# A change to a kernel

A Trainium2 kernel in raw Bass. Each change is traced through the code before it is run; then its result is given, and at the end why.

## The inputs

From the reference program:

~~~python
kernel_name = 'mk_vit_tower_d1_tok_img1024_r4_3a5fec'
~~~

The reference program's inputs, by name, type and shape:

~~~text
x: float32 [32, 3, 96, 96]
L0_tok_W_lin: float32 [256, 768]
L0_tok_b_lin: float32 [256]
L0_tok_class_token: float32 [1, 1, 256]
L0_tok_position_embeddings: float32 [1, 37, 256]
L0_attn_Wq: float32 [256, 256]
L0_attn_Wk: float32 [256, 256]
L0_attn_Wv: float32 [256, 256]
L0_attn_Wc: float32 [256, 256]
L0_ffn_w1: float32 [1024, 256]
L0_ffn_conv_w: float32 [1024, 1, 3]
L0_ffn_conv_b: float32 [1024]
L0_ffn_w2: float32 [256, 1024]
~~~

## The kernel

This version passes the check below. Parts that the changes do not touch are left out, as marked.

~~~python
import concourse.bass as bass
from concourse import mybir
from contextlib import ExitStack
def vit_tower(nc: bass.Bass, x, w_lin, b_lin, cls, pos, wq, wk, wv, wc, w1, conv_w, conv_b, w2, out):
    fp32 = mybir.dt.float32
    fp32r = mybir.dt.float32r
    bf16 = mybir.dt.bfloat16
    ALU = mybir.AluOpType
    ACT = mybir.ActivationFunctionType
    AX = mybir.AxisListType
    P = 128
    B, C, H, W = x.shape
    D, F = w_lin.shape
    HID = w1.shape[0]
    PS = 16
    HP, WP = H // PS, W // PS
    L = HP * WP + 1
    KF = F // P
    KD = D // P
    KH = HID // P
    HB = 16
    NHALF = B // HB
    TI = P // L
    SIZES = [8, 9, 9, 6]
    assert sum(SIZES) == B
    G = len(SIZES)
    FIRST = [sum(SIZES[:g]) for g in range(G)]
    T = [n * L for n in SIZES]
    TILES = [[(i * L, min(TI, n - i) * L) for i in range(0, n, TI)] for n in SIZES]
    NT = [len(tiles) for tiles in TILES]
    DONE = [sum(NT[:g]) for g in range(G + 1)]
    TM, NTM = max(T), max(NT)
    R = TI * L
    EPS_LN, EPS_K, EPS_Q = 1e-5, 1e-6, 1e-5
    ROUND = 1.5 * 2.0 ** 23
    QMAX = 127.0
    BANK = 512
    NPAIR = 4
    BY_POOL = (1, 3)
    def tiles(name, g):
        return [(name + "01", g)] + [(name + "2", g)] * (NT[g] > 2)
    def step_uses(g):
        f, e = g - 1, g - 2
        up, down, nxt = f >= 0, e >= 0, g + 1 < G
        use = [("v", g)] + (tiles("f2_", g - 3) if g >= 3 else []) + [("q", g)]
        use += [("emb01", g + 1)] * (nxt and g > 0) + [("xqT", f)] * up + [("w2T",)] * (g == 1)
        use += [("scale", e)] * down + [("x", 1, k) for k in range(KF)] * (g == 0)
        use += [("emb2", g + 1)] * (nxt and NT[min(g + 1, G - 1)] > 2)
        use += [("w1T",)] * (g == 0) + [("f1", f, i) for i in range(KH // 2 - 1)] * up + tiles("wc", g)
        use += [("f1", f, KH // 2 - 1)] * up + (tiles("f2_", e) if g == G - 1 else [])
        return use + [("hnT", g + 1), ("k", g + 1)] * nxt
    ring = [("lin", 0), ("lin", 1)] + [("x", 0, k) for k in range(KF)]
    ring += tiles("emb", 0) + [("emb01", 1), ("wsum",), ("hnT", 0), ("k", 0)]
    ring += [u for g in range(G) for u in step_uses(g)]
    ring += [("xqT", G - 1)] + [("f1", G - 1, i) for i in range(KH // 2)]
    ring += [("scale", G - 2), ("scale", G - 1)] + tiles("f2_", G - 2) + tiles("f2_", G - 1)
    pair_of = {key: n % NPAIR for n, key in enumerate(ring)}
    before = {key: ring[n - NPAIR] for n, key in enumerate(ring) if n >= NPAIR}
    with ExitStack() as ctx:
        def sb(name, shape, dt=fp32):
            return ctx.enter_context(nc.sbuf_tensor(name, shape, dt))
        def channels(name, k, dt=fp32, at=None, pitch=None):
            flat = sb(name, [P, k * TM], dt)[:, :] if at is None else at.bitcast(dt)
            if pitch:
                return lambda g: flat[:, :k * pitch].rearrange("p (k t) -> p k t", k=k)[:, :, :T[g]]
            return lambda g: flat[:, :k * T[g]].rearrange("p (k t) -> p k t", k=k)
        def sem(name):
            return ctx.enter_context(nc.semaphore(name))
        x_flat = sb("x_flat", [P, C * PS * W])
        x_sb = x_flat[:HB * HP, :].rearrange("p (c m) -> p c m", c=C)
        x_r = sb("x_r", [HB * HP, C, WP, PS * PS])
        lin_sb = sb("lin_sb", [P, KD, F])
        linT = sb("linT", [P, KF, D])
        wq_sb, wk_sb, wv_sb, wc_sb = (sb(n, [P, KD, D]) for n in ("wq_sb", "wk_sb", "wv_sb", "wc_sb"))
        w1q = sb("w1q", [P, KH, D], bf16)
        w2q = sb("w2q", [P, KD, HID], bf16)
        w1T = sb("w1T", [P, KD, KH, P], fp32r)
        w2T = sb("w2T", [P, KH, D], bf16)
        cw_sb = sb("cw_sb", [P, KH, 3])
        cb_sb = sb("cb_sb", [P, KH])
        pos_sb = sb("pos_sb", [R, D])
        add_sb = sb("add_sb", [R, D])
        ident = sb("ident", [P, P])
        ident_b = sb("ident_b", [P, P], bf16)
        ones = sb("ones", [P, P])
        image_start = sb("image_start", [P, KD * TM])
        minus_half = sb("minus_half", [P, NTM])
        round_sb = sb("round_sb", [P, 1])
        unround_sb = sb("unround_sb", [P, 1])
        warm = sb("warm", [P, 1])
        busy = sb("busy", [P, 2 * P], bf16)
        wabs = sb("wabs", [P, 2])
        wmean = sb("wmean", [P, 2])
        wscale = sb("wscale", [P, 2])
        wstep = sb("wstep", [P, 2])
        xT = sb("xT", [P, KF, B * L])
        h1 = sb("h1", [R, 2, NTM, D])
        h2_all = sb("h2", [P, 3, NTM, D])
        h2 = h2_all[:R]
        o_sb = sb("o_sb", [R, 2, NTM, D])
        stats = sb("stats", [R, NTM, 6])
        mv = sb("mv", [R, NTM, 2])
        var1 = sb("var1", [R, NTM])
        nmean1 = sb("nmean1", [R, NTM])
        rstd1 = sb("rstd1", [R, NTM])
        hn = sb("hn", [R, NTM, D])
        hnT = channels("hnT", KD)
        k_sb = channels("k_sb", KD)
        kv_sb = channels("kv_sb", KD)
        ksum = channels("ksum", KD)
        kvsum = channels("kvsum", KD)
        krec = channels("krec", KD)
        mix = channels("mix", KD, fp32, x_flat[:, :KD * TM])
        tq = channels("tq", KD)
        o_t = channels("o_t", KD, fp32, x_flat[:, KD * TM:2 * KD * TM])
        stats2 = sb("stats2", [R, NTM, 6])
        mv2 = sb("mv2", [R, NTM, 2])
        var2 = sb("var2", [R, NTM])
        nmean2 = sb("nmean2", [R, NTM])
        rstd2 = sb("rstd2", [R, NTM])
        cen = sb("cen", [R, NTM, D])
        cmax = sb("cmax", [R, NTM])
        amax1 = sb("amax1", [R, NTM])
        step1 = sb("step1", [R, NTM])
        inv1 = sb("inv1", [R, NTM])
        fac1 = sb("fac1", [R, NTM])
        qr = sb("qr", [R, NTM, D])
        xq = sb("xq", [R, NTM, D])
        even = [t + t % 2 for t in T]
        xq_parts = [sb(name, [P, KD * max(even)], fp32r) for name in ("xq_hi", "xq_lo")]
        hi_padded, lo_padded = (
            lambda g, flat=flat: flat[:, :KD * even[g]].rearrange("p (k t) -> p k t", k=KD) for flat in xq_parts)
        xq_hi, xq_lo = (lambda g, part=part: part(g)[:, :, :T[g]] for part in (hi_padded, lo_padded))
        y_flat = sb("y", [P, KH * TM])
        y = channels("y", KH, fp32, y_flat[:, :], TM)
        act_h = channels("act_h", KH, fp32, x_flat[:, 2 * KD * TM:(2 * KD + KH) * TM], TM)
        hmax = sb("hmax", [P, TM])
        hmax_a = kv_sb(SIZES.index(max(SIZES)))[:, 0, :]
        amax2 = sb("amax2", [R, NTM])
        amc2 = sb("amc2", [R, NTM])
        inv2 = sb("inv2", [R, NTM])
        step2 = sb("step2", [R, 2, NTM])
        s_rep = sb("s_rep", [R, NTM, P])
        s_row = sb("s_row", [P, TM])
        z_flat = sb("z", [P, KH * TM])
        z = channels("z", KH, fp32, z_flat[:, :], TM)
        w1_sb = z_flat[:, :KH * D]
        w2_sb = y_flat[:, :KD * HID]
        q2 = channels("q2", KH, bf16, pitch=TM)
        spare = xT[:, :, :].rearrange("p k t -> p (k t)")
        last = [spare[:, i * KH * TM:(i + 1) * KH * TM] for i in range(2)] + [spare[:, 2 * KH * TM:2 * KH * TM + KH * TM // 2]]
        act_of, z_of, q2_of = ([buf(g) for g in range(G - 1)] + [channels("", KH, dt, at)(G - 1)] for buf, dt, at in (
            (act_h, fp32, last[0]), (z, fp32, last[1]), (q2, bf16, last[2])))
        pairs = [ctx.enter_context(nc.psum_tensor(f"pair{i}", [P, 2, BANK], fp32)) for i in range(NPAIR)]
        def pair(key):
            return pairs[pair_of[key]]
# ... lines 157 to 164 left out
        w1r_d, w2r_d, w1q_ok, w2q_ok, w1T_ps, w1T_ok, w2T_ps, w2T_ok = (sem(n) for n in (
            "w1r_d", "w2r_d", "w1q_ok", "w2q_ok", "w1T_ps", "w1T_ok", "w2T_ps", "w2T_ok"))
        x_ps, emb_ps, hnT_ps, k_ps, v_ps, q_ps, wc_ps, xqT_ps, f1_ps, max_ps, row_ps, f2_ps = (sem(n) for n in (
            "x_ps", "emb_ps", "hnT_ps", "k_ps", "v_ps", "q_ps", "wc_ps", "xqT_ps", "f1_ps", "max_ps", "row_ps",
            "f2_ps"))
        patches_ok, xT_ok, h1_ok, st1_ok, mv1_ok, var1_ok, rstd1_ok, hn_ok, hnT_ok = (sem(n) for n in (
            "patches_ok", "xT_ok", "h1_ok", "st1_ok", "mv1_ok", "var1_ok", "rstd1_ok", "hn_ok", "hnT_ok"))
        k_ok, kv_ok, keps_ok, ksum_ok, kvsum_ok, krec_ok, mix_ok, tq_ok, o_ok = (sem(n) for n in (
            "k_ok", "kv_ok", "keps_ok", "ksum_ok", "kvsum_ok", "krec_ok", "mix_ok", "tq_ok", "o_ok"))
# ... lines 174 to 176 left out
        qr_ok, xq_ok, hi_ok, lo_ok = (sem(n) for n in ("qr_ok", "xq_ok", "hi_ok", "lo_ok"))
        tap1_ok, tap0_ok, conv_ok, silu_ok, hmax_ok, am2_ok, amc2_ok, inv2_ok, step2_ok, rep_ok, row_ok = (
            sem(n) for n in ("tap1_ok", "tap0_ok", "conv_ok", "silu_ok", "hmax_ok", "am2_ok", "amc2_ok", "inv2_ok",
                             "step2_ok", "rep_ok", "row_ok"))
        z_ok, q2_ok, out_ok, mv_init = sem("z_ok"), sem("q2_ok"), sem("out_ok"), sem("mv_init")
        nm1_ok = sem("nm1_ok")
        xTv_ok = sem("xTv_ok")
        busy_ok = sem("busy_ok")
        tap2_ok, tap2_added, zv_ok, regrouped, gate_ok, hmaxh_ok, down_ok, last_ok = (
            sem(n) for n in (
            "tap2_ok", "tap2_added", "zv_ok", "regrouped", "gate_ok", "hmaxh_ok", "down_ok", "last_ok"))
        def roots1(g):
            return DONE[2] + g - 1
        def emptied(key):
            what, n = key[0], (key[1] if len(key) > 1 else 0)
            two, all_ = DONE[n] + min(2, NT[n]), DONE[n + 1]
            return {
                "lin": (lin_ok, n + 1), "x": (xT_ok, n * KF + key[-1] + 1 if what == "x" else 0),
                "emb01": (h1_ok, two), "emb2": (h1_ok, all_), "hnT": (hnT_ok, n + 1),
                "k": (k_ok, n + 1), "v": (kv_ok, n + 1), "q": (tq_ok, n + 1),
                "wc01": (h2_ok, two), "wc2": (h2_ok, all_), "xqT": (lo_ok, n + 1),
                "wsum": (wmean_d, 1), "w1T": (w1T_ok, 1), "w2T": (w2T_ok, 1),
                "f1": (conv_ok, n * (KH // 2) + key[-1] + 1 if what == "f1" else 0), "scale": (row_ok, n + 1),
                "f2_01": (down_ok, two), "f2_2": (down_ok, all_),
            }[what]
        def by_pool(f, i):
            return i in BY_POOL and (f, i) < (G - 2, 1)
        def own_taps(f, i):
            return 2 * sum(not by_pool(a, b) for a in range(f + 1) for b in range(KH // 2) if (a, b) < (f, i))
        def by_dve(f):
            return KH // 4 if f == G - 1 else 0
# ... lines 208 to 212 left out
        def _(sp):
            def load_x(half):
                for c in range(C):
                    if half >= 1:
                        sp.wait_ge(patches_ok, (half - 1) * C + c + 1)
                    sp.dma_start(x_sb[:, c, :], x_v[c, half * HB:(half + 1) * HB]).then_inc(x_in[half][c], 16)
            sp.dma_start(lin_sb[:, :, :], w_lin.rearrange("(k p) f -> p k f", p=P)).then_inc(lin_in, 16)
            load_x(0)
            for w_sb, w in ((wk_sb, wk), (wv_sb, wv), (wq_sb, wq)):
# ... lines 222 to 225 left out
            sp.dma_start(wc_sb[:, :, :], wc.rearrange("(k p) e -> p k e", p=P)).then_inc(wc_in, 16)
            sp.dma_start(cw_sb[:, :, :], conv_w.rearrange("(p j) o k -> p j (o k)", j=KH)).then_inc(conv_in, 16)
            sp.dma_start(cb_sb[:, :], conv_b.rearrange("(p j) -> p j", j=KH)).then_inc(conv_in, 16)
            load_x(1)
# ... lines 230 to 244 left out
        def _(pool):
# ... lines 246 to 253 left out
            nc.gpsimd.memset(round_sb[:, :], ROUND)
            nc.gpsimd.memset(unround_sb[:, :], -ROUND)
            nc.gpsimd.memset(minus_half[:, :], -0.5).then_inc(small_ok, 1)
            nc.gpsimd.memset(image_start[:, :], 1.0).then_inc(start_z, 1)
            pool.wait_ge(start_z, 1)
            nc.gpsimd.memset(image_start[:, :].rearrange("p (i l) -> p i l", l=L)[:, :, 0], 0.0).then_inc(start_ok, 1)
            pool.wait_ge(pos_in, 16 * TI)
            pool.wait_ge(bias_in, 16 * TI)
            pool.wait_ge(cls_in, 32)
            nc.gpsimd.tensor_tensor(pos_sb[:, :], pos_sb[:, :], add_sb[:, :], ALU.add).then_inc(pos_ok, 1)
            def inv_root_tile(g, j):
                pool.wait_ge(var1_ok, DONE[g] + j + 1)
                nc.gpsimd.tensor_tensor(rstd1[:, j:j + 1], var1[:, j:j + 1], minus_half[:R, j:j + 1],
                                        ALU.pow).then_inc(rstd1_ok, 1)
            def normalise_tile(g, j):
                n = TILES[g][j][1]
                pool.wait_ge(nm1_ok, 1)
                pool.wait_ge(rstd1_ok, DONE[g] + j + 1)
                nc.gpsimd.tensor_scalar(hn[:n, j, :], h1[:n, g % 2, j, :], nmean1[:n, j:j + 1], rstd1[:n, j:j + 1],
                                        ALU.add, ALU.mult).then_inc(hn_ok, 1)
            def inv_root(var, rstd, var_ok, rstd_ok, g):
                pool.wait_ge(var_ok, roots1(g) if var is var1 else g + 1)
                nc.gpsimd.tensor_tensor(rstd[:, :], var[:, :], minus_half[:R, :], ALU.pow).then_inc(rstd_ok, 1)
            def regroup(half):
                for c in range(C):
                    pool.wait_ge(x_in[half][c], 16)
                    pool.wait_ge(x_ps, (half - 1) * KF + (c + 1) * KF // C)
                    nc.gpsimd.tensor_scalar(x_r[:, c, :, :].rearrange("r w (p q) -> r w p q", q=PS),
                                            x_sb[:, c, :].rearrange("r (p w q) -> r w p q", p=PS, q=PS), 1.0, 1.0,
                                            ALU.mult, ALU.mult).then_inc(regrouped, 1)
            def normalise(g):
                if g >= 1:
                    pool.wait_ge(hnT_ps, g)
                pool.wait_ge(rstd1_ok, roots1(g))
                for j, (t0, n) in enumerate(TILES[g]):
                    nc.gpsimd.tensor_scalar(hn[:n, j, :], h1[:n, g % 2, j, :], nmean1[:n, j:j + 1],
                                            rstd1[:n, j:j + 1], ALU.add, ALU.mult).then_inc(hn_ok, 1)
            def centre(g):
                if g >= 1:
                    pool.wait_ge(qr_ok, DONE[g])
                pool.wait_ge(var2_ok, g + 1)
                for j, (t0, n) in enumerate(TILES[g]):
                    nc.gpsimd.tensor_scalar(cen[:n, j, :], h2[:n, g % 3, j, :], nmean2[:n, j:j + 1], 1.0, ALU.add,
                                            ALU.mult).then_inc(cen_ok, 1)
            def gate(g):
                pool.wait_ge(tq_ok, g + 1)
                nc.gpsimd.tensor_scalar(tq(g), tq(g), 1.0, 1.0, ALU.add, ALU.mult).then_inc(gate_ok, 1)
                pool.wait_ge(gate_ok, g + 1)
                pool.wait_ge(kvsum_ok, g + 1)
                if g >= 1:
                    pool.wait_ge(o_ok, g)
                nc.gpsimd.tensor_tensor(mix(g), kvsum(g), tq(g), ALU.mult).then_inc(mix_ok, 1)
            def round_tokens(g):
                if g >= 1:
                    pool.wait_ge(xqT_ps, g)
                pool.wait_ge(fac1_ok, g + 1)
                for j, (t0, n) in enumerate(TILES[g]):
                    pool.wait_ge(qr_ok, DONE[g] + j + 1)
                    nc.gpsimd.tensor_scalar(xq[:n, j, :], qr[:n, j, :], -ROUND, step1[:n, j:j + 1], ALU.add,
                                            ALU.mult).then_inc(xq_ok, 1)
            def add_last_tap(f, i):
                pool.wait_ge(conv_ok, f * (KH // 2) + i + 1)
                yv, uv = (t[:, 2 * i:2 * i + 2, :].rearrange("p k (i l) -> p k i l", l=L)[:, :, :, :L - 1]
                          for t in (y(f), act_of[f]))
                nc.gpsimd.tensor_tensor(yv, yv, uv, ALU.add).then_inc(tap2_added, 1)
            def add_residual(f):
                for j, (t0, n) in enumerate(TILES[f]):
                    pool.wait_ge(down_ok, DONE[f] + j + 1)
                    nc.gpsimd.tensor_tensor(o_sb[:n, f % 2, j, :], o_sb[:n, f % 2, j, :], h2[:n, f % 3, j, :],
                                            ALU.add).then_inc(out_ok, 1)
            def scale_hidden(f):
                pool.wait_ge(row_ok, f + 1)
                for i in range(by_dve(f), KH // 2):
                    if 1 <= f < G - 1:
                        pool.wait_ge(q2_ok, KH // 2 * (f - 1) + i + 1)
                    nc.gpsimd.tensor_tensor(z_of[f][:, 2 * i:2 * i + 2, :], act_of[f][:, 2 * i:2 * i + 2, :],
                                            s_row[:, :T[f]].unsqueeze(1).to_broadcast([P, 2, T[f]]),
                                            ALU.mult).then_inc(z_ok, 1)
            pool.wait_ge(small_ok, 1)
            for j in range(NT[0]):
                inv_root_tile(0, j)
            for j in range(NT[1] - 1):
                inv_root_tile(1, j)
            regroup(1)
            for g in range(G):
                f, e = g - 1, g - 2
                if f >= 0:
                    round_tokens(f)
                gate(g)
                if g == 0:
                    inv_root_tile(1, NT[1] - 1)
                    normalise_tile(1, NT[1] - 1)
                if e >= 0:
                    scale_hidden(e)
                if 0 < g < G - 1:
                    inv_root(var1, rstd1, var1_ok, rstd1_ok, g + 1)
                    normalise(g + 1)
                if g < G - 1:
                    if f >= 0:
                        for i in BY_POOL:
                            add_last_tap(f, i)
                    centre(g)
                    inv_root(var2, rstd2, var2_ok, rstd2_ok, g)
                    if e >= 0:
                        add_residual(e)
            centre(G - 1)
            inv_root(var2, rstd2, var2_ok, rstd2_ok, G - 1)
            round_tokens(G - 1)
            add_residual(G - 3)
            scale_hidden(G - 2)
            scale_hidden(G - 1)
            add_residual(G - 2)
        @block.tensor
        def _(pe):
            def take(key):
                if key in before:
                    pe.wait_ge(*emptied(before[key]))
                    if before[key][0] == "x":
                        pe.wait_ge(xTv_ok, before[key][1] * KF + before[key][2] + 1)
                return pair(key)
            def keep_busy(ps, n):
                for _ in range(n):
                    nc.tensor.matmul(ps[:, 1, :2 * P], busy[:, :P], busy[:, :], start=True, stop=True)
            def transpose_lin():
                pe.wait_ge(busy_ok, 1)
                keep_busy(pair(("lin", 0)), 22)
                pe.wait_ge(ident_ok, 1)
                pe.wait_ge(lin_in, 16)
                for n in range(2):
                    ps = take(("lin", n))
                    for k in range(4 * n, min(4 * n + 4, KF)):
                        for d in range(KD):
                            at = (k % 2) * D + d * P
                            last = nc.tensor.transpose(ps[:, (k % 4) // 2, at:at + P], lin_sb[:, d, k * P:(k + 1) * P],
                                                       ident[:, :])
                    last.then_inc(lin_ps, 1)
            def transpose_x(half):
                for k in range(KF):
                    c, f0 = k // 2, (k % 2) * P
                    ps = take(("x", half, k))
                    if half == 0 and k % 2 == 0:
                        keep_busy(ps, (18, 8, 12)[c])
                    pe.wait_ge(regrouped if half else patches_ok, c + 1)
                    n = HB * HP
                    for wp in range(WP):
                        at = (wp % 3) * n
                        last = nc.tensor.transpose(ps[:, wp // 3, at:at + n], x_r[:, c, wp, f0:f0 + P], ident[:n, :n])
                    last.then_inc(x_ps, 1)
            def embed(g, j):
                t0, n = TILES[g][j]
                ps = take(("emb01" if j == 0 else "emb2", g)) if j != 1 else pair(("emb01", g))
                if g == 0 and j == 0:
                    keep_busy(ps, 4)
                for copied in (xT_ok, xTv_ok):
                    pe.wait_ge(copied, KF * ((FIRST[g] + (t0 + n) // L - 1) // HB + 1))
                for k in range(KF):
                    last = nc.tensor.matmul(ps[:n, j % 2, :D], xT[:, k, FIRST[g] * L + t0:FIRST[g] * L + t0 + n], linT[:, k, :],
                                            start=(k == 0), stop=(k == KF - 1))
                last.then_inc(emb_ps, 1)
            def to_channels(g, key, src, src_ok, signal):
                ps = take((key, g))
                for j, (t0, n) in enumerate(TILES[g]):
                    pe.wait_ge(src_ok, DONE[g] + j + 1)
                    for d in range(KD):
                        last = nc.tensor.transpose(ps[:, d, t0:t0 + n], src[:n, j, d * P:(d + 1) * P], ident[:n, :n])
                last.then_inc(signal, 1)
            def project(g, key, w_sb, signal):
                ps = take((key, g))
                pe.wait_ge(hnT_ok, g + 1)
                for e in range(KD):
                    for d in range(KD):
                        last = nc.tensor.matmul(ps[:, e, :T[g]], w_sb[:, d, e * P:(e + 1) * P], hnT(g)[:, d, :],
                                                start=(d == 0), stop=(d == KD - 1))
                last.then_inc(signal, 1)
            def attn_out(g):
                pe.wait_ge(o_ok, g + 1)
                for j, (t0, n) in enumerate(TILES[g]):
                    if j != 1:
                        ps = take(("wc01" if j == 0 else "wc2", g))
                    for d in range(KD):
                        last = nc.tensor.matmul(ps[:n, j % 2, :D], o_t(g)[:, d, t0:t0 + n], wc_sb[:, d, :],
                                                start=(d == 0), stop=(d == KD - 1))
                    last.then_inc(wc_ps, 1)
# ... lines 437 to 447 left out
                            n += 1
                last.then_inc(f1_ps, 1)
            def ffn_max(f):
                pe.wait_ge(hmax_ok, f + 1)
                ps = take(("scale", f))
                for j, (t0, n) in enumerate(TILES[f]):
                    last = nc.tensor.transpose(ps[:n, 0, j * P:(j + 1) * P], hmax[:, t0:t0 + n], ident[:, :])
                last.then_inc(max_ps, 1)
            def ffn_row(f):
                pe.wait_ge(rep_ok, f + 1)
                ps = pair(("scale", f))
                for j, (t0, n) in enumerate(TILES[f]):
                    last = nc.tensor.transpose(ps[:, 1, t0:t0 + n], s_rep[:n, j, :], ident[:n, :n])
                last.then_inc(row_ps, 1)
            def down_banks(f):
                ps = take(("f2_01", f))
                return list(zip([ps[:, 0], ps[:, 1]] + ([take(("f2_2", f))[:, 0]] if NT[f] > 2 else []), TILES[f]))
            def down_chunks(f, banks, k0, k1):
                for k in range(k0, k1):
                    pe.wait_ge(q2_ok, KH // 2 * f + k // 2 + 1)
                    for ps, (t0, n) in banks:
                        last = nc.tensor.matmul(ps[:n, :D], q2_of[f][:, k, t0:t0 + n], w2T[:, k, :],
                                                start=(k == 0), stop=(k == KH - 1))
                        if k == KH - 1:
                            last.then_inc(f2_ps, 1)
            def ffn_down(f):
                pe.wait_ge(w2T_ok, 1)
                ps = take(("f2_01", f))
                down_chunks(f, [(ps[:, j], tile) for j, tile in enumerate(TILES[f][:2])], 0, KH)
                if NT[f] > 2:
                    ps = take(("f2_2", f))
                    down_chunks(f, [(ps[:, 0], TILES[f][2])], 0, KH)
            def weight_sum():
                pe.wait_ge(wabs_ok, 2)
                pe.wait_ge(ones_ok, 1)
                ps = take(("wsum",))
                nc.tensor.matmul(ps[:, 0, 0:2], ones[:, :], wabs[:, :], start=True, stop=True).then_inc(wsum_ps, 1)
            def transpose_up_weights():
                pe.wait_ge(identb_ok, 1)
                pe.wait_ge(w1q_ok, 1)
                ps = take(("w1T",))[:, :, :].bitcast(bf16)
                for d in range(KD):
                    for k in range(KH):
                        last = nc.tensor.transpose(ps[:, d, k * P:(k + 1) * P], w1q[:, k, d * P:(d + 1) * P],
                                                   ident_b[:, :])
                last.then_inc(w1T_ps, 1)
            def transpose_down_weights():
                pe.wait_ge(w2q_ok, 1)
                ps = take(("w2T",))[:, :, :].bitcast(bf16)
                w2v = w2q[:, :, :].rearrange("p d (c k) -> p d k c", k=KH)
                for k in range(KH):
                    for d in range(KD):
                        at = (k % 4) * D + d * P
                        last = nc.tensor.transpose(ps[:, k // 4, at:at + P], w2v[:, d, k, :], ident_b[:, :])
                last.then_inc(w2T_ps, 1)
            transpose_lin()
            transpose_x(0)
            pe.wait_ge(lin_ok, 2)
            for j in range(NT[0]):
                embed(0, j)
            embed(1, 0)
            weight_sum()
            embed(1, 1)
            pe.wait_ge(attn_w_in, 48)
            to_channels(0, "hnT", hn, hn_ok, hnT_ps)
            project(0, "k", wk_sb, k_ps)
            for g in range(G):
                f, e = g - 1, g - 2
                project(g, "v", wv_sb, v_ps)
                if g >= 3:
                    ffn_down(g - 3)
                project(g, "q", wq_sb, q_ps)
                if 0 < g < G - 1:
                    embed(g + 1, 0)
                if f >= 0:
                    to_channels(f, "xqT", xq, xq_ok, xqT_ps)
                if 0 < g < G - 1:
                    embed(g + 1, 1)
                if g == 1:
                    transpose_down_weights()
                if e >= 0:
                    ffn_max(e)
                if g == 0:
                    transpose_x(1)
                if g + 1 < G and NT[g + 1] > 2:
                    embed(g + 1, 2)
                if e >= 0:
                    ffn_row(e)
                if f >= 0:
                    for i in range(KH // 2 - 1):
                        ffn_up(f, i)
                if g == 0:
                    transpose_up_weights()
                    pe.wait_ge(wc_in, 16)
                attn_out(g)
                if f >= 0:
                    ffn_up(f, KH // 2 - 1)
                if g == G - 1:
                    ffn_down(e)
                if g + 1 < G:
                    to_channels(g + 1, "hnT", hn, hn_ok, hnT_ps)
                    project(g + 1, "k", wk_sb, k_ps)
            to_channels(G - 1, "xqT", xq, xq_ok, xqT_ps)
            for i in range(KH // 2):
                ffn_up(G - 1, i)
            ffn_max(G - 2)
            ffn_row(G - 2)
            ffn_max(G - 1)
            banks = down_banks(G - 2)
            down_chunks(G - 2, banks, 0, 3)
            ffn_row(G - 1)
            down_chunks(G - 2, banks, 3, KH)
            down_chunks(G - 1, down_banks(G - 1), 0, KH)
        @block.scalar
        def _(act):
            for i in range(TI):
                act.dma_start(pos_sb[i * L + 1:(i + 1) * L, :], pos[0, 1:, :]).then_inc(pos_in, 16)
                act.dma_start(add_sb[i * L + 1:(i + 1) * L, :],
                              b_lin.unsqueeze(0).to_broadcast([L - 1, D])).then_inc(bias_in, 16)
            act.dma_start(pos_sb[0:(TI - 1) * L + 1:L, :], pos[0, 0:1, :].to_broadcast([TI, D])).then_inc(cls_in, 16)
            act.dma_start(add_sb[0:(TI - 1) * L + 1:L, :], cls[0].to_broadcast([TI, D])).then_inc(cls_in, 16)
            act.wait_ge(ones_ok, 1)
            nc.scalar.activation(warm[:, :], ones[:, 0:1], ACT.Exp)
            act.wait_ge(xT_zero, 1)
            for n in range(2):
                k0, k1 = 4 * n, min(4 * n + 4, KF)
                act.wait_ge(lin_ps, n + 1)
                nb = (k1 - k0) // 2
                nc.scalar.copy(linT[:, k0:k1, :].rearrange("p (b k) d -> p b (k d)", b=nb),
                               pair(("lin", n))[:, :nb, :]).then_inc(lin_ok, 1)
            def collect_x(half):
                for k in range(KF):
                    act.wait_ge(x_ps, half * KF + k + 1)
                    n = HB * HP
                    dst = xT_v[:, k, half * HB:(half + 1) * HB, 1:].rearrange("p b (hp wp) -> p wp b hp", wp=WP)
                    nc.scalar.copy(dst[:, :3], pair(("x", half, k))[:, 0, :3 * n].rearrange(
                        "p (w b h) -> p w b h", w=3, b=HB)).then_inc(xT_ok, 1)
            def evacuate(key, ps_ready, count, dst, done):
                act.wait_ge(ps_ready, count)
                nc.scalar.copy(dst, pair(key)[:, :, :T[key[1]]]).then_inc(done, 1)
            def keys_exp(g):
                act.wait_ge(k_ps, g + 1)
                if g >= 1:
                    act.wait_ge(ksum_ok, g)
                nc.scalar.activation(k_sb(g), pair(("k", g))[:, :, :T[g]], ACT.Exp).then_inc(k_ok, 1)
            def query_tanh(g):
                act.wait_ge(q_ps, g + 1)
                if g >= 1:
                    act.wait_ge(o_ok, g)
                nc.scalar.activation(tq(g), pair(("q", g))[:, :, :T[g]], ACT.Tanh, scale=0.5).then_inc(tq_ok, 1)
            def scale_tokens(g):
                act.wait_ge(fac1_ok, g + 1)
                if g >= 1:
                    act.wait_ge(xq_ok, DONE[g])
                for j, (t0, n) in enumerate(TILES[g]):
                    nc.scalar.activation(qr[:n, j, :], cen[:n, j, :], ACT.Identity, bias=round_sb[:n, :],
                                         scale=fac1[:n, j:j + 1]).then_inc(qr_ok, 1)
            def conv_middle(f, i):
                act.wait_ge(f1_ps, f * (KH // 2) + i + 1)
                if f >= 1:
                    act.wait_ge(silu_ok, (f - 1) * (KH // 2) + i + 1)
                for b in range(2):
                    k = 2 * i + b
                    nc.scalar.activation(y(f)[:, k, :], pair(("f1", f, i))[:, b, :T[f]], ACT.Identity, bias=cb_sb[:, k:k + 1],
                                         scale=cw_sb[:, k, 1:2]).then_inc(tap1_ok, 1)
                if by_pool(f, i):
                    if f >= 1:
                        act.wait_ge(z_ok, (f - 1) * (KH // 2) + i + 1)
                        act.wait_ge(hmax_ok, f)
                    for b in range(2):
                        k = 2 * i + b
                        src = pair(("f1", f, i))[:, b, :T[f]].rearrange("p (i l) -> p i l", l=L)[:, :, 1:]
                        dst = act_of[f][:, k, :].rearrange("p (i l) -> p i l", l=L)[:, :, :L - 1]
                        nc.scalar.activation(dst, src, ACT.Copy, scale=cw_sb[:, k, 2:3]).then_inc(tap2_ok, 1)
            def silu(f, i):
                act.wait_ge(conv_ok, f * (KH // 2) + i + 1)
                if by_pool(f, i):
                    act.wait_ge(tap2_added, f * len(BY_POOL) + BY_POOL.index(i) + 1)
                if 1 <= f < G - 1:
                    act.wait_ge(z_ok, (f - 1) * (KH // 2) + i + 1)
                    act.wait_ge(hmax_ok, f)
                nc.scalar.activation(act_of[f][:, 2 * i:2 * i + 2, :], y(f)[:, 2 * i:2 * i + 2, :],
                                     ACT.Silu).then_inc(silu_ok, 1)
            def scale_down(f):
                act.wait_ge(step2_ok, f + 1)
                for j, (t0, n) in enumerate(TILES[f]):
                    act.wait_ge(f2_ps, DONE[f] + j + 1)
                    if f >= 2:
                        act.wait_ge(stored[f % 2], 32 * sum(NT[f % 2:f:2]))
                    ps = pair(("f2_01" if j < 2 else "f2_2", f))
                    nc.scalar.activation(o_sb[:n, f % 2, j, :], ps[:n, j % 2, :D], ACT.Copy,
                                         scale=step2[:n, f % 2, j:j + 1]).then_inc(down_ok, 1)
            def scale_row(f):
                act.wait_ge(inv2_ok, f + 1)
                nc.scalar.copy(s_rep[:, :, :], inv2[:, :].unsqueeze(2).to_broadcast([R, NTM, P])).then_inc(rep_ok, 1)
                act.wait_ge(row_ps, f + 1)
                if f >= 1:
                    act.wait_ge(z_ok, f * (KH // 2))
                nc.scalar.copy(s_row[:, :T[f]], pair(("scale", f))[:, 1, :T[f]]).then_inc(row_ok, 1)
            def weight_sums():
                magnitudes = h2_all[:, :, :, :].rearrange("p a b d -> p (a b d)")[:, :KH * D]
                for n, (w_sb, w_in) in enumerate(((w1_sb, w1_in), (w2_sb, w2_in))):
                    act.wait_ge(w_in, 16)
                    if n >= 1:
                        act.wait_ge(wabs_ok, n)
                    nc.scalar.activation(magnitudes, w_sb[:, :], ACT.Abs, accum_out=wabs[:, n:n + 1]).then_inc(wabs_ok, 1)
            def collect_hi(g):
                act.wait_ge(xqT_ps, g + 1)
                if g >= 1:
                    act.wait_ge(f1_ps, g * (KH // 2))
                nc.scalar.copy(xq_hi(g), pair(("xqT", g))[:, :, :T[g]]).then_inc(hi_ok, 1)
            collect_x(0)
            weight_sums()
            act.wait_ge(conv_in, 32)
            def keys(g):
                if g >= 1:
                    act.wait_ge(q_ps, g)
                evacuate(("hnT", g), hnT_ps, g + 1, hnT(g), hnT_ok)
                keys_exp(g)
            def round_weights(n, w_sb, r_d):
                nc.scalar.activation(w_sb[:, :], w_sb[:, :], ACT.Identity, bias=round_sb[:, :],
                                     scale=wscale[:, n:n + 1]).then_inc(r_d, 1)
            def ternary_weights(w_sb, wqq, r_d, ok):
                act.wait_ge(r_d, 1)
                nc.scalar.activation(wqq[:, :, :].rearrange("p a b -> p (a b)"), w_sb[:, :], ACT.Sign,
                                     bias=unround_sb[:, :]).then_inc(ok, 1)
            evacuate(("hnT", 0), hnT_ps, 1, hnT(0), hnT_ok)
            act.wait_ge(small_ok, 1)
            act.wait_ge(wscale_ok, 1)
            round_weights(0, w1_sb, w1r_d)
            keys_exp(0)
            ternary_weights(w1_sb, w1q, w1r_d, w1q_ok)
            round_weights(1, w2_sb, w2r_d)
            for g in range(G):
                f, e = g - 1, g - 2
                if f >= 0:
# ... lines 684 to 727 left out
        def _(dve):
            def regroup(c):
                dve.wait_ge(x_in[0][c], 16)
                nc.vector.tensor_copy(x_r[:, c, :, :].rearrange("r w (p q) -> r w p q", q=PS),
                                      x_sb[:, c, :].rearrange("r (p w q) -> r w p q", p=PS, q=PS)).then_inc(
                                          patches_ok, 1)
            def collect_second_bank(half, k0, k1):
                n = HB * HP
                for k in range(k0, k1):
                    dve.wait_ge(x_ps, half * KF + k + 1)
                    dst = xT_v[:, k, half * HB:(half + 1) * HB, 1:].rearrange("p b (hp wp) -> p wp b hp", wp=WP)
                    nc.vector.tensor_copy(dst[:, 3:6], pair(("x", half, k))[:, 1, :3 * n].rearrange(
                        "p (w b h) -> p w b h", w=3, b=HB)).then_inc(xTv_ok, 1)
            def embed_add(g, j):
                    t0, n = TILES[g][j]
                    if g >= 2:
                        dve.wait_ge(h2_ok, DONE[g - 1])
                    dve.wait_ge(emb_ps, DONE[g] + j + 1)
                    ps = pair(("emb01" if j < 2 else "emb2", g))
                    nc.vector.tensor_tensor(h1[:n, g % 2, j, :], ps[:n, j % 2, :D], pos_sb[:n, :], ALU.add).then_inc(h1_ok, 1)
            def moments(g, src, src_ok, st, mvv, nmean, var, st_ok, mv_ok, var_ok):
                for j, (t0, n) in enumerate(TILES[g]):
                    dve.wait_ge(src_ok, DONE[g] + j + 1)
                    nc.vector.bn_stats(st[:n, j, :], src[:n, g % src.shape[1], j, :]).then_inc(st_ok, 1)
                for j, (t0, n) in enumerate(TILES[g]):
                    dve.wait_ge(st_ok, DONE[g] + j + 1)
                    nc.vector.bn_aggr(mvv[:n, j, :], st[:n, j, :]).then_inc(mv_ok, 1)
                dve.wait_ge(mv_ok, DONE[g + 1])
                nc.vector.tensor_scalar(nmean[:, :], mvv[:, :, 0], -1.0, None, ALU.mult)
                nc.vector.tensor_scalar(var[:, :], mvv[:, :, 1], EPS_LN, None, ALU.add).then_inc(var_ok, 1)
            def key_values(g):
                dve.wait_ge(v_ps, g + 1)
                dve.wait_ge(k_ok, g + 1)
                nc.vector.tensor_tensor(kv_sb(g), pair(("v", g))[:, :, :T[g]], k_sb(g), ALU.mult).then_inc(kv_ok, 1)
                first = k_sb(g).rearrange("p d (i l) -> p d i l", l=L)[:, :, :, 0]
                dve.wait_ge(kv_ok, g + 1)
                nc.vector.tensor_scalar(first, first, EPS_K, None, ALU.add).then_inc(keps_ok, 1)
            def running_sums(g):
                dve.wait_ge(start_ok, 1)
                dve.wait_ge(keps_ok, g + 1)
                nc.vector.tensor_tensor_scan(ksum(g).rearrange("p d t -> p (d t)"), image_start[:, :KD * T[g]],
                                             k_sb(g).rearrange("p d t -> p (d t)"), 0.0, ALU.mult,
                                             ALU.add).then_inc(ksum_ok, 1)
                nc.vector.tensor_tensor_scan(kvsum(g).rearrange("p d t -> p (d t)"), image_start[:, :KD * T[g]],
                                             kv_sb(g).rearrange("p d t -> p (d t)"), 0.0, ALU.mult,
                                             ALU.add).then_inc(kvsum_ok, 1)
            def keys_reciprocal(g, d):
                dve.wait_ge(ksum_ok, g + 1)
                nc.vector.reciprocal(krec(g)[:, d, :], ksum(g)[:, d, :]).then_inc(krec_ok, 1)
            def running_mean(g):
                dve.wait_ge(krec_ok, KD * (g + 1))
                dve.wait_ge(mix_ok, g + 1)
                if g >= 1:
                    dve.wait_ge(wc_ps, DONE[g])
                nc.vector.tensor_tensor(o_t(g), mix(g), krec(g), ALU.mult).then_inc(o_ok, 1)
            def residual(g):
                if g >= 3:
                    dve.wait_ge(out_ok, DONE[g - 2])
                for j, (t0, n) in enumerate(TILES[g]):
                    dve.wait_ge(wc_ps, DONE[g] + j + 1)
                    ps = pair(("wc01" if j < 2 else "wc2", g))
                    nc.vector.scalar_tensor_tensor(h2[:n, g % 3, j, :], ps[:n, j % 2, :D], 0.5, h1[:n, g % 2, j, :], ALU.mult,
                                                   ALU.add).then_inc(h2_ok, 1)
# ... lines 791 to 807 left out
            def collect_lo(g):
                dve.wait_ge(hi_ok, g + 1)
                nc.vector.tensor_tensor(xq_lo(g), pair(("xqT", g))[:, :, :T[g]], xq_hi(g).bitcast(fp32),
                                        ALU.subtract).then_inc(lo_ok, 1)
            def conv_sides(f, i):
                ps = pair(("f1", f, i))
                yv = y(f).rearrange("p k (i l) -> p k i l", l=L)
                if by_pool(f, i):
                    dve.wait_ge(tap2_ok, 2 * (f * len(BY_POOL) + BY_POOL.index(i) + 1))
                for b in range(2):
                    k, v = 2 * i + b, ps[:, b, :T[f]].rearrange("p (i l) -> p i l", l=L)
                    dve.wait_ge(tap1_ok, f * KH + k + 1)
                    last = nc.vector.scalar_tensor_tensor(yv[:, k, :, 1:], v[:, :, :L - 1], cw_sb[:, k, 0:1],
                                                          yv[:, k, :, 1:], ALU.mult, ALU.add)
                    if not by_pool(f, i):
                        last.then_inc(tap0_ok, 1)
                if not by_pool(f, i):
                    done = own_taps(f, i)
                    for b in range(2):
                        k, v = 2 * i + b, ps[:, b, :T[f]].rearrange("p (i l) -> p i l", l=L)
                        dve.wait_ge(tap0_ok, done + b + 1)
                        last = nc.vector.scalar_tensor_tensor(yv[:, k, :, :L - 1], v[:, :, 1:], cw_sb[:, k, 2:3],
                                                              yv[:, k, :, :L - 1], ALU.mult, ALU.add)
                last.then_inc(conv_ok, 1)
            def largest(f, k0, k1, to):
                dve.wait_ge(silu_ok, f * (KH // 2) + k1 // 2)
                return nc.vector.tensor_reduce(to, act_of[f][:, k0:k1, :].rearrange("p k t -> p t k"), AX.X, ALU.max,
                                               apply_absolute_value=True)
            def hidden_max(f):
                if f >= 1:
                    dve.wait_ge(max_ps, f)
                largest(f, 0, KH, hmax[:, :T[f]]).then_inc(hmax_ok, 1)
            def hidden_max_first(f):
                largest(f, 0, KH // 2, hmax_a[:, :T[f]]).then_inc(hmaxh_ok, 1)
            def hidden_max_second(f):
                dve.wait_ge(max_ps, f)
                largest(f, KH // 2, KH, hmax[:, :T[f]]).then_inc(hmaxh_ok, 1)
                dve.wait_ge(hmaxh_ok, 2 * (f - G + 3))
                nc.vector.tensor_tensor(hmax[:, :T[f]], hmax[:, :T[f]], hmax_a[:, :T[f]], ALU.max).then_inc(hmax_ok, 1)
            def hidden_scales(f):
                dve.wait_ge(max_ps, f + 1)
                ps = pair(("scale", f))
                for j, (t0, n) in enumerate(TILES[f]):
                    last = nc.vector.tensor_reduce(amax2[:n, j:j + 1], ps[:n, 0, j * P:(j + 1) * P], AX.X, ALU.max)
                last.then_inc(am2_ok, 1)
                dve.wait_ge(am2_ok, f + 1)
                nc.vector.tensor_scalar(amc2[:, :], amax2[:, :], EPS_Q, 1.0 / QMAX, ALU.max, ALU.mult).then_inc(amc2_ok, 1)
                dve.wait_ge(amc2_ok, f + 1)
                nc.vector.reciprocal(inv2[:, :], amc2[:, :]).then_inc(inv2_ok, 1)
                nc.vector.tensor_scalar(step2[:, f % 2, :], amc2[:, :], wmean[:R, 1:2], None, ALU.mult).then_inc(step2_ok, 1)
            def quantise_hidden(f, i0=0, i1=KH // 2):
                for i in range(by_dve(f)):
                    dve.wait_ge(row_ok, f + 1)
                    nc.vector.tensor_tensor(z_of[f][:, 2 * i:2 * i + 2, :], act_of[f][:, 2 * i:2 * i + 2, :],
                                            s_row[:, :T[f]].unsqueeze(1).to_broadcast([P, 2, T[f]]),
                                            ALU.mult).then_inc(zv_ok, 1)
                for i in range(i0, i1):
                    if i < by_dve(f):
                        dve.wait_ge(zv_ok, i + 1)
                    else:
                        dve.wait_ge(z_ok, f * (KH // 2) + i + 1 - by_dve(f))
                    if 1 <= f < G - 1:
                        dve.wait_ge(f2_ps, DONE[f])
                    nc.vector.tensor_scalar(q2_of[f][:, 2 * i:2 * i + 2, :], z_of[f][:, 2 * i:2 * i + 2, :], ROUND, ROUND, ALU.add,
                                            ALU.subtract).then_inc(q2_ok, 1)
            def finish_last():
                f = G - 1
                dve.wait_ge(step2_ok, G)
                for j, (t0, n) in enumerate(TILES[f]):
                    dve.wait_ge(f2_ps, DONE[f] + j + 1)
                    if f >= 2:
                        dve.wait_ge(stored[f % 2], 32 * sum(NT[f % 2:f:2]))
                    ps = pair(("f2_01" if j < 2 else "f2_2", f))
                    nc.vector.scalar_tensor_tensor(o_sb[:n, f % 2, j, :], ps[:n, j % 2, :D], step2[:n, f % 2, j:j + 1],
                                                   h2[:n, f % 3, j, :], ALU.mult, ALU.add).then_inc(last_ok, 1)
# ... lines 883 to 891 left out
            for t in (mv, mv2, cmax, amax2):
                last = nc.vector.memset(t[:, :, :] if len(t.shape) == 3 else t[:, :], 1.0)
            last.then_inc(mv_init, 1)
            dve.wait_ge(mv_init, 1)
            def first_moments(g):
                moments(g, h1, h1_ok, stats, mv, nmean1, var1, st1_ok, mv1_ok, var1_ok)
            def second_moments(g):
                moments(g, h2, h2_ok, stats2, mv2, nmean2, var2, st2_ok, mv2_ok, var2_ok)
            def tile_moments(g, j):
                n, done = TILES[g][j][1], DONE[g] + j + 1
                embed_add(g, j)
                dve.wait_ge(h1_ok, done)
                nc.vector.bn_stats(stats[:n, j, :], h1[:n, g % 2, j, :]).then_inc(st1_ok, 1)
                dve.wait_ge(st1_ok, done)
                nc.vector.bn_aggr(mv[:n, j, :], stats[:n, j, :]).then_inc(mv1_ok, 1)
                dve.wait_ge(mv1_ok, done)
                nc.vector.tensor_scalar(var1[:, j:j + 1], mv[:, j, 1:2], EPS_LN, None, ALU.add).then_inc(var1_ok, 1)
            def tile_normalise(g, j):
                n = TILES[g][j][1]
                if g >= 1:
                    dve.wait_ge(hnT_ps, g)
                dve.wait_ge(rstd1_ok, DONE[g] + j + 1)
                nc.vector.tensor_scalar(hn[:n, j, :], h1[:n, g % 2, j, :], mv[:n, j, 0:1], rstd1[:n, j:j + 1],
                                        ALU.subtract, ALU.mult).then_inc(hn_ok, 1)
            dve.wait_ge(pos_ok, 1)
            for j in range(NT[0]):
# ... lines 918 to 989 left out
_INS = ['x', 'L0_tok_W_lin', 'L0_tok_b_lin', 'L0_tok_class_token', 'L0_tok_position_embeddings', 'L0_attn_Wq',
        'L0_attn_Wk', 'L0_attn_Wv', 'L0_attn_Wc', 'L0_ffn_w1', 'L0_ffn_conv_w', 'L0_ffn_conv_b', 'L0_ffn_w2']
_OUTS = [((32, 37, 256), 'float32')]
def kernel(**inputs):
# ... lines 994 to 999 left out
    for name in _INS:
        a = _np.ascontiguousarray(inputs[name])
        arrays[f"in_{name}_dram"] = a
        args.append(nc.dram_tensor(f"in_{name}_dram", a.shape, _mybir.dt.from_np(a.dtype), kind="ExternalInput").ap())
    for i, (shape, dtype) in enumerate(_OUTS):
        dt = _mybir.dt.from_np(_np.dtype(dtype))
        args.append(nc.dram_tensor(f"out_{i}_dram", shape, dt, kind="ExternalOutput").ap())
    vit_tower(nc, *args)
    r = _run(nc, [arrays], core_ids=[0])
    got = tuple(r.results[0][f"out_{i}_dram"] for i in range(len(_OUTS)))
    return got[0]
~~~

## The check

Each version is built for the chip and then run in the instruction-level simulator with its race detector on. The run must end, and the outputs must be finite and agree with the reference within bounds. A version can fail by a data race, a semaphore race, a deadlock, NaN or inf, wrong values, a read of memory that it has not written, or a refusal by the build. The simulator fills memory that was never written with NaN and refuses most reads of bytes that still belong to an earlier tile.

## Change 1, to the kernel above

~~~diff
--- before.py
+++ after.py
@@ -36,7 +36,7 @@
     QMAX = 127.0
     BANK = 512
     NPAIR = 4
-    BY_POOL = (1, 3)
+    BY_POOL = (0, 1, 2, 3)
     def tiles(name, g):
         return [(name + "01", g)] + [(name + "2", g)] * (NT[g] > 2)
     def step_uses(g):
@@ -71,6 +71,8 @@
         x_r = sb("x_r", [HB * HP, C, WP, PS * PS])
         lin_sb = sb("lin_sb", [P, KD, F])
         linT = sb("linT", [P, KF, D])
+        lin_flat = lin_sb[:, :, :].rearrange("p d f -> p (d f)")
+        tap2 = [lin_flat[:, n * 2 * TM:(n + 1) * 2 * TM].rearrange("p (b t) -> p b t", b=2) for n in range(2)]
         wq_sb, wk_sb, wv_sb, wc_sb = (sb(n, [P, KD, D]) for n in ("wq_sb", "wk_sb", "wv_sb", "wc_sb"))
         w1q = sb("w1q", [P, KH, D], bf16)
         w2q = sb("w2q", [P, KD, HID], bf16)
@@ -313,8 +315,9 @@
                                             ALU.mult).then_inc(xq_ok, 1)
             def add_last_tap(f, i):
                 pool.wait_ge(conv_ok, f * (KH // 2) + i + 1)
-                yv, uv = (t[:, 2 * i:2 * i + 2, :].rearrange("p k (i l) -> p k i l", l=L)[:, :, :, :L - 1]
-                          for t in (y(f), act_of[f]))
+                nth = f * len(BY_POOL) + BY_POOL.index(i)
+                yv, uv = (t.rearrange("p k (i l) -> p k i l", l=L)[:, :, :, :L - 1]
+                          for t in (y(f)[:, 2 * i:2 * i + 2, :], tap2[nth % 2][:, :, :T[f]]))
                 nc.gpsimd.tensor_tensor(yv, yv, uv, ALU.add).then_inc(tap2_added, 1)
             def add_residual(f):
                 for j, (t0, n) in enumerate(TILES[f]):
@@ -507,9 +510,9 @@
                 embed(0, j)
             embed(1, 0)
             weight_sum()
+            to_channels(0, "hnT", hn, hn_ok, hnT_ps)
             embed(1, 1)
             pe.wait_ge(attn_w_in, 48)
-            to_channels(0, "hnT", hn, hn_ok, hnT_ps)
             project(0, "k", wk_sb, k_ps)
             for g in range(G):
                 f, e = g - 1, g - 2
@@ -611,14 +614,14 @@
                     nc.scalar.activation(y(f)[:, k, :], pair(("f1", f, i))[:, b, :T[f]], ACT.Identity, bias=cb_sb[:, k:k + 1],
                                          scale=cw_sb[:, k, 1:2]).then_inc(tap1_ok, 1)
                 if by_pool(f, i):
-                    if f >= 1:
-                        act.wait_ge(z_ok, (f - 1) * (KH // 2) + i + 1)
-                        act.wait_ge(hmax_ok, f)
+                    nth = f * len(BY_POOL) + BY_POOL.index(i)
+                    if nth >= 2:
+                        act.wait_ge(tap2_added, nth - 1)
                     for b in range(2):
-                        k = 2 * i + b
                         src = pair(("f1", f, i))[:, b, :T[f]].rearrange("p (i l) -> p i l", l=L)[:, :, 1:]
-                        dst = act_of[f][:, k, :].rearrange("p (i l) -> p i l", l=L)[:, :, :L - 1]
-                        nc.scalar.activation(dst, src, ACT.Copy, scale=cw_sb[:, k, 2:3]).then_inc(tap2_ok, 1)
+                        dst = tap2[nth % 2][:, b, :T[f]].rearrange("p (i l) -> p i l", l=L)[:, :, :L - 1]
+                        nc.scalar.activation(dst, src, ACT.Copy,
+                                             scale=cw_sb[:, 2 * i + b, 2:3]).then_inc(tap2_ok, 1)
             def silu(f, i):
                 act.wait_ge(conv_ok, f * (KH // 2) + i + 1)
                 if by_pool(f, i):
~~~

### Trace

1. The hunks, in order.
 - `BY_POOL` goes from `(1, 3)` to `(0, 1, 2, 3)`. It feeds `by_pool`, `own_taps`, the tap counts in `conv_middle`, `conv_sides` and `silu`, and the Pool loop `for i in BY_POOL`.
 - `lin_flat` and `tap2` are new: two views over `lin_sb`, each `[P, 2, TM]`.
 - `add_last_tap` reads `tap2[nth % 2]` instead of `act_of[f]`.
 - On PE, `to_channels(0, "hnT", ...)` moves ahead of `embed(1, 1)`.
 - `conv_middle` writes `tap2[nth % 2]`, drops its waits on `z_ok` and `hmax_ok`, and gains `tap2_added >= nth - 1`.

2. Sizes. The output `(32, 37, 256)` gives L=37 and D=256, so KD=2 and TI=128//37=3. `SIZES = [8, 9, 9, 6]` gives G=4, NT=[3,3,3,2], DONE=[0,3,6,9,11], T=[296,333,333,222] and TM=333. The pair that holds `w1T` has 1024 bf16 per bank, filled by `KH * P`, so KH=8 and KH//2=4. KF=6, since F=768.

3. Does `tap2` fit, and is `lin_sb` free by then? Each view is 2*333=666 floats, so the two cover [0, 1332). `lin_sb` has KD*F=1536 floats per partition. Its DMA is waited on by PE (`lin_in`, 16), and its readers are the transposes counted in `lin_ps`. ACT runs `act.wait_ge(lin_ps, n + 1)` for n=0,1 before any `conv_middle`. The body of `transpose_lin` shows `last.then_inc(lin_ps, 1)` once per bank pair, and PE matmuls complete in order. The reuse is ordered.

4. Who writes the bytes that `add_last_tap` reads? The destination in `conv_middle` is `[:, :, :L - 1]` of each image for b=0 and b=1, and the reader takes the same `:L - 1` columns. DVE's `dve.wait_ge(tap2_ok, 2 * (nth + 1))` comes before its last increment of `conv_ok`, and Pool waits for `conv_ok`. Pool therefore never reads columns that ACT did not write.

5. Can ACT overwrite a `tap2` slot that Pool still reads? Slots alternate. At nth=2 (slot 0) ACT waits for `tap2_added >= 1`, which is the add of nth=0. At nth=5 it waits for 4, the add of nth=3. At nth=7 it waits for 6, the add of nth=5. Each Pool add increments on completion, and each wait names the previous user of the slot. This closes.

6. Do the dropped waits matter? `z_ok` and `hmax_ok` protected `act_of[f]`, which `conv_middle` no longer writes. `silu` still writes it and keeps `act.wait_ge(z_ok, ...)` and `act.wait_ge(hmax_ok, f)` for 1 <= f < G-1. For `y(f)`, `conv_middle` keeps `silu_ok`. For f=0, `act_h` lies over `x_flat`. `silu(0, 0)` waits for the first `tap2_added`, which Pool issues after its `regroup(1)` instructions. Those were already consumed through `regrouped` by PE's `transpose_x(1)`, ahead of `ffn_up(0, ...)`. No new race is seen here.

7. Operands: the Pool add uses SBUF only. ACT reads PSUM fp32 and writes SBUF fp32. The PSUM reads for tap 2 finish before DVE touches the pair, by the `tap2_ok` wait. Both are legal.

8. The PE move: does the ring still match? The ring starts `lin0, lin1, x0..x5, emb01(0), emb2(0), emb01(1), wsum, hnT(0), k(0)`, at positions 0 to 13. `hnT(0)` at 12 uses pair 0, and its predecessor `emb01(0)` empties at `h1_ok >= 2`. `embed(1, 1)` has j=1, so it takes nothing and uses pair 2, held by `emb01(1)`. `v(0)` at 14 waits for `h1_ok >= 5`. The bank use holds.

9. Does the move close a cycle? PE now waits for `hn_ok >= 3` before it raises `emb_ps` to 5. If DVE ran `tile_moments(1, 1)`, which waits for `emb_ps >= 5`, before the last `tile_normalise(0, 2)`, both would stop. That order sits in the omitted lines after `for j in range(NT[0]):`, so this stays open and carries no weight.

10. Which steps are now `by_pool`? The function is `i in BY_POOL and (f, i) < (G - 2, 1)`, so the bound is (2, 1).
 - f=0: i=0..3, all true.
 - f=1: i=0..3, all true.
 - f=2: (2,0) < (2,1) is true; (2,1) and later are false.
 - f=3: all false.
 With the old tuple `(1, 3)`, (2,0) was not a member and (2,1) was not below the bound, so f=2 had no Pool step. It now has one.

11. How many times does Pool run `add_last_tap`? The only calls are inside `for g in range(G)`, under `if g < G - 1:` and `if f >= 0:`.
 - g=0: f=-1, none.
 - g=1: f=0, i=0..3, `tap2_added` reaches 4.
 - g=2: f=1, i=0..3, `tap2_added` reaches 8.
 - g=3: `g < G - 1` is 3 < 3, false.
 The code after the loop calls `centre`, `inv_root`, `round_tokens`, `add_residual` and `scale_hidden`, with no `add_last_tap`. The Pool lines left out come before the constant memsets. The final count is 8.

12. What waits for (2,0)? `conv_middle(2, 0)` has nth = 2*4+0 = 8 and waits for `tap2_added >= 7`, which is met. It writes `tap2[0]` and raises `tap2_ok` to 18. `conv_sides(2, 0)` waits for 2*(8+1)=18, met, does tap 0 only and raises `conv_ok`. `silu(2, 0)` then runs `act.wait_ge(tap2_added, f * len(BY_POOL) + BY_POOL.index(i) + 1)`, which is 2*4+0+1 = 9. The count stops at 8, so ACT waits for ever.

13. Is `silu(2, 0)` surely issued, its call being in omitted ACT lines? The printed waiters demand it: `conv_middle(3, 0)` waits for `silu_ok >= (3-1)*4+0+1 = 9`, and `largest` for f=2 waits for `silu_ok` at 10 or 12. Only `silu` raises `silu_ok`. If the call were absent, those would hang instead.

14. The other counts at (2,1): `own_taps(2, 1)` sums `not by_pool` over earlier steps, all of which are Pool steps, and gives 0. `tap0_ok` waits for 1 and 2, which match that step's own increments. DVE's count is consistent; only the Pool call is missing.

15. Weighing. The slot reuse of `tap2` is ordered, and the PE move depends on unseen DVE order. The `silu(2, 0)` wait for 9 against a total of 8 fails on every schedule, and `hmax`, `scale`, `z` and the stores of the later groups depend on it. The forecast is a hang, met before the third group's hidden layer is finished.

Verdict before the run: it deadlocks (chance of passing: 2 in 100).

### Result

The version deadlocked.

~~~text
DeadlockException: Deadlock detected!
simulate(): machine quiescent with 11 timeline(s) still parked — deadlock:
  Core 0: ACT is stuck at I-1364 (EventSemaphore, just before kernel.py:632): tap2_added (Sem204) is 8 and must be >= 9. Everything found on this core that adds to it has run; PL I-229 (TensorTensor, kernel.py:321) is the last in program order.
  Core 0: DVE is stuck at I-1891 (TensorScalarPtr, kernel.py:823): tap1_ok (Sem185) is 20 and must be >= 21. ACT I-1368 (Activation, kernel.py:614) would add 1, but comes 3 instructions after I-1364, where ACT is stuck; 11 more instructions would add to it.
  Core 0: PL is stuck at I-274 (EventSemaphore, just before kernel.py:314): fac1_ok (Sem180) is 3 and must be >= 4. DVE I-1912 (TensorScalarPtr, kernel.py:810) would add 1, but comes 11 instructions after I-1891, where DVE is stuck.
  Core 0: SP is stuck at I-80 (DMACopy, kernel.py:240): out_ok (Sem198) is 3 and must be >= 4. PL I-279 (TensorTensor, kernel.py:325) would add 1, but comes 3 instructions after I-274, where PL is stuck; 5 more i
~~~

## Trying a fix

Step 12 found this: ACT I-1364 is the `tap2_added` wait of `silu(2, 0)`, 9 against 8. `by_pool` admits (2, 0), yet Pool adds taps only for f=0 and f=1. Its bound must end where those calls end, restoring the DVE path for f=2.

~~~diff
--- before.py
+++ after.py
@@ -203,5 +203,5 @@
             }[what]
         def by_pool(f, i):
-            return i in BY_POOL and (f, i) < (G - 2, 1)
+            return i in BY_POOL and f < G - 2
         def own_taps(f, i):
             return 2 * sum(not by_pool(a, b) for a in range(f + 1) for b in range(KH // 2) if (a, b) < (f, i))
~~~

All eight steps of f=0 and f=1 stay with Pool, so `tap2_added` and the highest wait on it are both 8. For f=2 and f=3 DVE adds both taps, and `own_taps` starts at 0 and grows by 2 a step, matching `tap0_ok`. No group from f=2 on used Pool before the change either. The remaining risk is a race over `lin_sb` in lines left out, or one that the hang hid; it looks small. Chance of passing: 90 in 100.

The patched version passed the check.

The run confirms that the narrower bound clears the hang, and the patched version was not run on a chip. The patch cures the fault: waits and adds now agree. It gives up Pool's last tap at (2, 0), which goes back to DVE. Issuing `add_last_tap(2, 0)` in the g=3 pass of the Pool loop is another place to mend, untested. The `tap2` buffers and the moved `to_channels` passed together, so neither is proven alone.

## Why change 1 failed

The deciding rule comes from the code: each step that waits for a Pool add needs one issued. `by_pool` sets the waits, while `if g < G - 1` sets the adds, and nothing ties the two bounds together. In the original kernel the tuple `(1, 3)` kept them in agreement, since it left out the one index that the bound admits for the third group.

A chip would hang too, not run: the missing increment is in the program, and the Trainium skill's "Debugging Trainium Hangs" names unsatisfiable semaphore waits as a cause of hangs.

The trace in hindsight. The forecast of the trace was right, and by the real cause. Steps 10 to 12 decided it, and they hold.

Step 9's doubt about a cycle from the moved `to_channels` is settled in the simulator: the failing run got to the third group, and the patched version keeps that move and passes. The patched version also keeps the `tap2` buffers for all eight steps of f=0 and f=1. Step 2 inferred KH=8 from the PSUM shape; the message's 21 for `tap1_ok`, 2*8+4+1, agrees. Step 13 reasoned round left-out ACT lines, and the message confirms the stuck wait. Step 11 leaned on left-out Pool lines; the message confirms its final count.

To carry over. When a constant selects which steps another engine handles, list the steps the predicate accepts, edge pairs such as (2, 0) included, and compare them with the steps for which that engine's loop really issues the work.
